# A change to a kernel

A Trainium2 kernel in raw Bass. Each change is traced through the code before it is run; then its result is given, and at the end why.

## The inputs

From the reference program:

~~~python
kernel_name = 'mk_adj_seq_d2_adj_r2_1f9991'
~~~

The reference program's inputs, by name, type and shape:

~~~text
x: float32 [16, 512, 256]
adj: int32 [16, 512, 512]
L0_gnn_Wq: float32 [2, 128, 256]
L0_gnn_bq: float32 [2, 128]
L0_gnn_Wk: float32 [2, 128, 256]
L0_gnn_bk: float32 [2, 128]
L0_gnn_Wc: float32 [2, 256, 256]
L0_gnn_ln_g: float32 [2, 256]
L0_gnn_ln_b: float32 [2, 256]
L1_gnn_Wq: float32 [256, 256]
L1_gnn_bq: float32 [256]
L1_gnn_Wk: float32 [256, 256]
L1_gnn_bk: float32 [256]
L1_gnn_Wv: float32 [256, 256]
L1_gnn_bv: float32 [256]
L1_gnn_Wo: float32 [256, 256]
L1_gnn_bo: float32 [256]
L1_gnn_gamma: float32 [256]
L1_gnn_beta: float32 [256]
~~~

## The kernel

This version passes the check below. Parts that the changes do not touch are left out, as marked.

~~~python
from contextlib import ExitStack
import concourse.bass as bass
from concourse import mybir
P = 128
NB, N, D = 16, 512, 256
F = 128
H, HD = 8, 32
NT = N // P
DC = D // P
LN_EPS = 1e-5
L0_SCALE = float(F) ** -0.5
L1_SCALE = float(HD) ** -0.5
MASKED = -1e30
ALL_MASKED = 1e28
BIG = 3e38
LOOP_SLOTS = [("H", 2, "i"), ("L", 1, "i+1"), ("H", 3, "i"), ("H", 4, "i"), ("H", 5, "i"), ("L", 0, "i+2"),
              ("H", 6, "i"), ("H", 7, "i"), ("H", 0, "i+1"), ("H", 1, "i+1")]
LOOPS = NB - 2
TAIL_SLOTS = ([("H", 2, "i"), ("L", 1, "i+1")] + [("H", h, "i") for h in range(3, 8)]
              + [("H", h, "i+1") for h in range(8)])
AHEAD = 3
LOOP_JOBS = [
    ("V", 1, "i", 0, (0, 1)),
    ("X", 0, "i+2", 0, (0, 2)),
    ("M", None, "i+2", 0, (3,)),
    ("QK", 1, "i+2", 0, (4, 5)),
    ("AV", 1, "i+1", 1, (6, 7, 8, 9)),
    ("OG", 1, "i", 0, (11, 13, 16)),
    ("N", None, "i+1", 1, (11,)),
    ("M", None, "i+2", 1, (11,)),
    ("R", None, "i", 0, (13,)),
    ("X2", 0, "i+1", 0, (14, 15)),
    ("XW", 0, "i+2", 0, (16, 18)),
    ("QH", 0, "i+1", 0, (20, 21)),
    ("AV", 0, "i+2", 0, (22, 24, 24, 25)),
    ("QH", 0, "i+1", 1, (26, 28)),
    ("N", None, "i+2", 0, (27,)),
    ("X", 1, "i+2", 1, (29, 29)),
    ("R", None, "i", 1, (31,)),
    ("OG", 0, "i", 1, (31, 33, 34)),
    ("QK", 1, "i+2", 1, (32, 32)),
    ("XW", 1, "i+2", 1, (35, 39)),
    ("WO", 0, "i", 0, (37, 37)),
]
PRO_BLOCKS = [
    ([("L", 0, 0)], [("X", 0, 0, 0), ("S", 1, 0, 0), ("QK", 0, 0, 0)],
     [("XW", 1, 0, 0, (0, 0)), ("W", None, 0, 1, (1,)), ("AV", 0, 0, 0, (2, 3, 3, 3)), ("N", None, 0, 0, (3,))]),
    ([("L", 1, 0)], [("X", 1, 0, 1), ("QK", 0, 0, 1)],
     [("M", None, 1, 0, (0,)), ("XW", 1, 0, 1, (0, 0)), ("W", None, 0, 2, (1,)), ("AV", 0, 0, 1, (2, 3, 3, 3)), ("X", 1, 1, 0, (3, 3)), ("N", None, 0, 1, (3,)), ("M", None, 1, 1, (3,)),
      ("X2", 0, 0, 0, (3, 3)), ("QK", 1, 1, 0, (3, 3)), ("QH", 0, 0, 0, (3, 3)), ("XW", 1, 1, 0, (3, 3)),
      ("QH", 0, 0, 1, (3, 3))]),
    ([("L", 0, 1), ("H", 0, 0), ("H", 1, 0)], [],
     [("AV", 1, 1, 0, (2, 3, 4, 4)), ("N", None, 1, 0, (5,)),
      ("X", 1, 1, 1, (7, 7)), ("QK", 0, 1, 1, (9, 9)), ("XW", 1, 1, 1, (10, 11))]),
]
TAIL_JOBS = [
    ("V", 0, "i", 0, (0, 0)),
    ("AV", 1, "i+1", 1, (6, 8, 8, 9)),
    ("R", None, "i", 0, (10,)),
    ("N", None, "i+1", 1, (11,)),
    ("OG", 1, "i", 0, (11, 12, 14)),
    ("X2", 0, "i+1", 0, (13, 13)),
    ("QH", 0, "i+1", 0, (15, 16)),
    ("QH", 1, "i+1", 1, (18, 19)),
    ("OG", 1, "i", 1, (26, 28, 29)),
    ("R", None, "i", 1, (26,)),
    ("V", 0, "i+1", 0, (30, 31)),
    ("WO", 0, "i", 0, (33, 35)),
    ("R", None, "i+1", 0, (42,)),
    ("OG", 0, "i+1", 0, (43, 45, 48)),
    ("R", None, "i+1", 1, (59,)),
    ("OG", 0, "i+1", 1, (59, 59, 59)),
    ("WO", 1, "i+1", 0, (59, 59)),
]
PARTS = {"AV": 4, "OG": 3, "R": 1, "N": 1, "S": 1, "W": 1, "M": 1}
DVE_TILES, LAST_DVE_TILES = (3,), (1, 3)
def graph_attention(nc, x, adj, l0, l1, out):
    fp32, fp16, bf16, i32 = mybir.dt.float32, mybir.dt.float16, mybir.dt.bfloat16, mybir.dt.int32
    ALU, ACT = mybir.AluOpType, mybir.ActivationFunctionType
# ... lines 80 to 83 left out
    with ctx:
        def sb(name, shape, dt=fp32):
            return ctx.enter_context(nc.sbuf_tensor(name, shape, dt))
        def sem(name):
            return ctx.enter_context(nc.semaphore(name))
# ... lines 89 to 94 left out
        wo1 = sb("wo1", [P, DC, D])
        bq0 = sb("bq0", [P, 2])
        bk0 = sb("bk0", [P, 2])
        bq1 = sb("bq1", [P, DC])
        bk1 = sb("bk1", [P, DC])
        gain_c = sb("gain_c", [P, 2, DC])
        shift_c = sb("shift_c", [P, 2, DC])
        bx1 = sb("bx1", [P, D], fp16)
        mean_64 = sb("mean_64", [P, P], fp16)
        bv1 = sb("bv1", [P, D])
        gain = sb("gain", [P, 3, D])
        shift = sb("shift", [P, 3, D])
# ... lines 107 to 117 left out
        kt0 = sb("kt0", [P, 2, N], fp16)
        xw = sb("xw", [P, 2, NT, D], fp16)
        pt_l = sb("pt_l", [P, 2, NT, N], fp16)
        y_l = sb("y_l", [P, NT, D])
        xt2 = sb("xt2", [P, 2, DC, N], fp16)
        parts = sb("parts", [P, DC, 4, N], fp16)
        stack = sb("stack", [P, H, 2, N], fp16)
        v1 = sb("v1", [P, NT, D])
        pt_h = sb("pt_h", [P, 4, NT, N])
        rb = sb("rb", [P, N])
# ... lines 128 to 138 left out
        r_h = sb("r_h", [P, 4, NT])
        r_wide = ot[:, 1].rearrange("p (t h d) -> p t h d", t=NT, h=4)
        stats = {s: sb(f"stats_{s}", [P, NT, 6]) for s in "LF"}
        moments = {s: sb(f"moments_{s}", [P, NT, 2]) for s in "LF"}
        minus_mean = {s: sb(f"minus_mean_{s}", [P, NT]) for s in "LF"}
        var_eps = {s: sb(f"var_eps_{s}", [P, NT]) for s in "LF"}
        rstd = {s: sb(f"rstd_{s}", [P, NT]) for s in "LF"}
        shift_wide = rb[:].rearrange("p (l c n) -> p l c n", l=2, c=DC)
        bo1 = ot[:, 1, 0:D]
        adj_spare = mask_h[:].rearrange("p t n -> p (t n)").bitcast(i32).rearrange("p (t n) -> p t n", t=2)
        raw_flat = pt_h[:].rearrange("p h t n -> p (h t n)")
        raw, at = {}, 0
        for name, width in (("wq0", 2 * DC * F), ("wk0", 2 * DC * F), ("wc0", 2 * DC * D),
                            ("wq1", DC * D), ("wk1", DC * D), ("wv1", DC * D)):
            raw[name] = raw_flat[:, at:at + width]
            at += width
        ps_s = [ctx.enter_context(nc.psum_tensor(f"ps_s{n}", [P, N], fp32)) for n in range(2)]
        ps_t = [ctx.enter_context(nc.psum_tensor(f"ps_t{n}", [P, NT, P], fp32)) for n in range(2)]
        ps_j = [[ctx.enter_context(nc.psum_tensor(f"ps_j{a}{h}", [P, N], fp32)) for h in range(2)]
                for a in range(2)]
        bounce = nc.dram_tensor("bounce", [DC, 4, HD, 4, N], fp16).ap()
        weights_in = sem("weights_in")
        ident_zero, ident_in, half_in = sem("ident_zero"), sem("ident_in"), sem("half_in")
        mean_in, bo_added, bx1_hi = sem("mean_in"), sem("bo_added"), sem("bx1_hi")
        pt_lo_ready, xw_hi = sem("pt_lo_ready"), sem("xw_hi")
        x_in, adj_in = sem("x_in"), sem("adj_in")
        mask0_ready, mask1_ready = sem("mask0_ready"), sem("mask1_ready")
        maskh_ready = [sem(f"maskh{r}_ready") for r in range(NT)]
        scores_done, masked, exps = sem("scores_done"), sem("masked"), sem("exps")
        transposed, copied_act, copied_dve = sem("transposed"), sem("copied_act"), sem("copied_dve")
        done = {j: sem(f"{j}_done") for j in
                ("X", "QK", "AV", "XW", "X2", "Q", "K", "V", "O", "RB", "WO")}
        xt_hi, qk_hi, xt2_hi = sem("xt_hi"), sem("qk_hi"), sem("xt2_hi")
        xt_ready, qk_ready, xw_ready = sem("xt_ready"), sem("qk_ready"), sem("xw_ready")
        xt2_ready, v_ready = sem("xt2_ready"), sem("v_ready")
        weights0_in, biases_in, wide_ready = sem("weights0_in"), sem("biases_in"), sem("wide_ready")
        bias_sums, bias_ready = sem("bias_sums"), sem("bias_ready")
        scaled, weights_hi, weights_ready = sem("scaled"), sem("weights_hi"), sem("weights_ready")
        hi_ready = {j: sem(f"{j}_hi_ready") for j in "QK"}
        lo_ready = {j: sem(f"{j}_lo_ready") for j in "QK"}
        bounced = [sem(f"bounced{c}") for c in range(DC)]
        stacked = [sem(f"stacked{c}") for c in range(DC)]
        rinv_ready, r_l_ready = sem("rinv_ready"), sem("r_l_ready")
        sum_f_ready, r_h_ready, r_wide_ready = sem("sum_f_ready"), sem("r_h_ready"), sem("r_wide_ready")
        rb_ready, ot_ready = sem("rb_ready"), sem("ot_ready")
        y_ready = {s: sem(f"y_ready_{s}") for s in "LF"}
        stats_ready = {s: sem(f"stats_ready_{s}") for s in "LF"}
        aggregated = {s: sem(f"aggregated_{s}") for s in "LF"}
        moments_ready = {s: sem(f"moments_ready_{s}") for s in "LF"}
        rstd_ready = {s: sem(f"rstd_ready_{s}") for s in "LF"}
        normed = {s: sem(f"normed_{s}") for s in "LF"}
        gained = {s: sem(f"gained_{s}") for s in "LF"}
        ln_done = {s: sem(f"ln_done_{s}") for s in "LF"}
        xres_ready, out_stored = sem("xres_ready"), sem("out_stored")
        last_rows, last_stored = sem("last_rows"), sem("last_stored")
        waits_passed = sem("waits_passed")
        FIRST = 2
        N_WEIGHTS0_IN = 2 + 3 + 3
        N_BIASES_IN = 5
        N_WEIGHTS_IN = 2 + 2 * 3
        def slots_before(i):
            return sum(len(slots) for slots, _, _ in PRO_BLOCKS) + len(LOOP_SLOTS) * i
        LAST_SLOTS = slots_before(LOOPS) + len(TAIL_SLOTS) - H
        def by_dve(q, r):
            return r in (LAST_DVE_TILES if isinstance(q, int) and q >= LAST_SLOTS else DVE_TILES)
        def copied(q, r):
            mine = [t for t in range(NT) if by_dve(q, t) == by_dve(q, r)]
            before = q * (len(DVE_TILES) if by_dve(q, r) else NT - len(DVE_TILES))
            if isinstance(q, int) and q >= LAST_SLOTS:
                more = (q - LAST_SLOTS) * (len(LAST_DVE_TILES) - len(DVE_TILES))
                before += more if by_dve(q, r) else -more
            return copied_dve if by_dve(q, r) else copied_act, before + mine.index(r) + 1
        def early(count, n):
            return isinstance(count, int) and count < n
        def settle(eng):
            eng.sem_inc(waits_passed, 1)
        def program(walk, loop):
            q, last = 0, []
            for n, (slots, pre, jobs) in enumerate(PRO_BLOCKS):
                after = ("H", 2, 0) if n == len(PRO_BLOCKS) - 1 else None
                walk(block(q, slots, pre=pre, jobs=jobs, last=last, after=after))
                q += len(slots)
                last += [row[:4] for row in (*pre, *jobs)]
            def named(rows, i):
                graph_of = {"i": i, "i+1": i + 1, "i+2": i + 2}
                return [tuple(graph_of.get(v, v) if isinstance(v, str) else v for v in row) for row in rows]
            def before_loop_body(i):
                return [("WO", 0, i - 1, 0), ("XW", 1, i + 1, 1)]
# ... lines 227 to 232 left out
        class block:
            def __init__(self, q0, slots, pre=(), jobs=(), last=(), before=False, after=None):
                self.q0, self.slots, self.before, self.after = q0, slots, before, after
                self.n = len(slots) * NT
                in_bank = {pair: (name, b, l) for name, pair, b, l in last if pair is not None}
                self.pre, self.jobs = [], {}
                for name, pair, b, l in pre:
# ... lines 240 to 246 left out
            def tile(self, k):
                s, r = k // NT, k % NT
                if s < len(self.slots):
                    return (self.q0 + s, r, *self.slots[s])
                return None if self.after is None else (self.q0 + s, r, *self.after)
            def tiles_at(self, k, ahead):
                first = not self.before and k == 0
                ks = range(0 if first else k + ahead, k + ahead + 1)
                return [t for t in map(self.tile, ks) if t is not None]
            def slot_of(self, kind, n, b):
                for s, (kind_, n_, b_) in enumerate(self.slots):
                    same_graph = b is b_ or (isinstance(b, int) and isinstance(b_, int) and b == b_)
                    if (kind_, n_) == (kind, n) and same_graph:
                        return self.q0 + s
                return self.q0 - 1
            def late_jobs(self, k):
                got = list(self.jobs.get(k - 1, ()))
                return got + (list(self.jobs.get(k, ())) if k >= self.n - 1 else [])
        PART_PAIRS = ((0, 0), (0, 1), (1, 0))
# ... lines 266 to 277 left out
        def _(sp):
            def load_adj(b, h):
                if not early(b, 1):
                    sp.wait_ge(mask0_ready, 2 * b + h)
                    settle(sp)
                dst = adj_spare if early(b, 1) and h == 1 else adj_t[:]
                sp.dma_start(dst, adj_v[b][:, 2 * h:2 * h + 2]).then_inc(adj_in, 16)
# ... lines 285 to 291 left out
            for name, src in (("wq1", l1["Wq"]), ("wk1", l1["Wk"]), ("wv1", l1["Wv"])):
                sp.dma_start(raw[name].rearrange("p (c e) -> p c e", c=DC),
                             src.rearrange("(c p) e -> p c e", p=P)).then_inc(weights0_in, 16)
            for dst, src in ((bq0, l0["bq"]), (bk0, l0["bk"]), (bq1, l1["bq"]), (bk1, l1["bk"])):
                sp.dma_start(dst[:], src).then_inc(biases_in, 16)
            load_adj(0, 0)
            load_adj(0, 1)
            sp.dma_start(bv1[:], l1["bv"].partition_broadcast(P)).then_inc(biases_in, 16)
            sp.dma_start(wo1[:], l1["Wo"].rearrange("(c p) e -> p c e", p=P)).then_inc(weights_in, 16)
            sp.dma_start(bo1, l1["bo"].partition_broadcast(P)).then_inc(weights_in, 16)
# ... lines 302 to 304 left out
            def load_x(b):
                sp.wait_ge(y_ready["L"], 2 * (2 * (b - 1) + 1))
                settle(sp)
                sp.dma_start(x0[:], x_v[b]).then_inc(x_in, 16)
            def copy_mask1(b):
                if not early(b, 1):
                    for r in range(NT):
                        sp.wait_ge(maskh_ready[r], 16 * b)
                        settle(sp)
                sp.wait_ge(mask0_ready, 2 * (b + 1))
                settle(sp)
                sp.dma_start(mask_a1[:], mask_a0[:]).then_inc(mask1_ready, 16)
            def copy_maskh(b, tiles, each):
                for r in range(NT):
                    sp.wait_ge(masked, tiles + each * (r + 1))
                    settle(sp)
                    sp.wait_ge(mask1_ready, 16 * (b + 1))
                    settle(sp)
                    sp.dma_start(mask_h[:, r], mask_a1[:, r]).then_inc(maskh_ready[r], 16)
            def stack_parts(c, b, tiles):
# ... lines 325 to 335 left out
                for s in range(4):
                    qa, ka = s // 2, 2 + s % 2
                    for dst, a in ((0, qa), (1, ka)):
                        sp.dma_start(stack[HD * s:HD * s + HD, 4 * c:4 * c + 4, dst, :],
                                     bounce[c, :, :, a, :].rearrange("g d n -> d g n")).then_inc(stacked[c], 16)
            load_adj(1, 0)
# ... lines 342 to 366 left out
        def _(pool):
# ... lines 368 to 373 left out
            def rstd_of(s, c):
                pool.wait_ge(moments_ready[s], c + 1)
                pool.tensor_tensor(rstd[s][:], var_eps[s][:], minus_half[:], ALU.pow).then_inc(rstd_ready[s], 1)
            def gain_and_shift(s, c, y, norm, dst):
                g = gain[:, norm:norm + 1, :].to_broadcast([P, NT, D])
                h = shift[:, norm:norm + 1, :].to_broadcast([P, NT, D])
                pool.tensor_tensor(dst[:], y[:], g, ALU.mult).then_inc(gained[s], 1)
                pool.wait_ge(gained[s], c + 1)
                pool.tensor_tensor(dst[:], dst[:], h, ALU.add).then_inc(ln_done[s], 1)
            def layer_norm_l0(b, l, dst):
                rstd_of("L", 2 * b + l)
                pool.wait_ge(normed["L"], 2 * b + l + 1)
                gain_and_shift("L", 2 * b + l, y_l, l, dst)
            def residual(b):
                pool.wait_ge(ln_done["L"], 2 * b + 2)
                settle(pool)
                pool.tensor_copy(y_f[:], x2[:]).then_inc(xres_ready, 1)
            def finish(b):
# ... lines 392 to 394 left out
                for t in range(NT):
                    last = pool.tensor_scalar(y_f[:, t], y_f[:, t], minus_mean["F"][:, t:t + 1],
                                              rstd["F"][:, t:t + 1], ALU.add, ALU.mult)
                last.then_inc(normed["F"], 1)
                pool.wait_ge(normed["F"], b + 1)
# ... lines 400 to 403 left out
            pool.wait_ge(weights_in, 16 * N_WEIGHTS_IN)
            pool.tensor_tensor(shift[:, 1], shift[:, 1], bo1, ALU.add).then_inc(bo_added, 1)
            pool.wait_ge(bo_added, 1)
            layer_norm_l0(0, 0, x1)
# ... lines 408 to 420 left out
        def _(pe):
            def bank(pair, half, before):
                name, b, l = before or (None, None, None)
                if name == "S":
                    pe.wait_ge(bias_ready, 1)
                if name == "X":
                    pe.wait_ge(xt_ready, 2 * (2 * b + l) + half + 1)
                if name == "QK":
                    pe.wait_ge(qk_ready, 2 * (2 * b + l) + half + 1)
                if name == "XW":
                    pe.wait_ge(xw_ready, 2 * (2 * b + l) + half + 1)
                if name == "AV":
                    pe.wait_ge(y_ready["L"], 2 * (2 * b + l) + half + 1)
# ... lines 434 to 460 left out
            def split_product(dst, lhs, rhs, chunks=DC, more=False):
                terms = [(a, c, e) for e in range(chunks) for a, c in PART_PAIRS]
                for n, (a, c, e) in enumerate(terms):
                    last = pe.matmul(dst, lhs(a, e), rhs(c, e), start=n == 0,
                                     stop=n == len(terms) - 1 and not more)
                return last
            def transposes(q, r, kind, n, b, before_last):
                pe.wait_ge(exps, NT * q + r + 1)
                if before_last is not None and before_last[2] == "L":
                    q_, r_, _, l, b_ = before_last
                    pe.wait_ge(pt_lo_ready, NT * (2 * b_ + l) + r_ + 1)
                if not early(NT * q + r, 2):
                    pe.wait_ge(*(copied(q, r - 2) if r >= 2 else copied(q - 1, r + 2)))
                for t in range(NT):
                    last = pe.transpose(ps_t[r % 2][:, t], probs[:, r, t * P:(t + 1) * P], ident[:])
                last.then_inc(transposed, 1)
            def job(name, pair, b, l, half, before, blk_):
                L = 2 * b + l
                if name == "S":
                    def shift_through(n, w, c0, shift_n):
                        for c in range(DC):
                            last = pe.matmul(ps_j[pair][1][:, n:n + 1], w(c)[:, c0:c0 + P],
                                             shift_c[:, shift_n, c:c + 1], start=c == 0, stop=c == DC - 1)
                        return last
                    bank(pair, 0, before)
                    bank(pair, 1, before)
                    pe.wait_ge(weights0_in, 16 * N_WEIGHTS0_IN)
                    pe.wait_ge(wide_ready, 1)
# ... lines 489 to 498 left out
                if name == "X":
# ... lines 500 to 503 left out
                    src = y_l if l else x0
                    out_bank = bank(pair, half, before)
                    for t in range(NT):
                        last = pe.transpose(out_bank[:, t * P:(t + 1) * P], src[:, t, half * P:(half + 1) * P], ident[:])
                    last.then_inc(done["X"], 1)
                if name == "X2":
                    if early(b, 1) and half == 0:
                        pe.wait_ge(weights_in, 16 * N_WEIGHTS_IN)
                    pe.wait_ge(normed["L"], 2 * b + 2)
                    out_bank = bank(pair, half, before)
                    for t in range(NT):
                        last = pe.transpose(out_bank[:, t * P:(t + 1) * P], y_l[:, t, half * P:(half + 1) * P], ident[:])
                    last.then_inc(done["X2"], 1)
                if name == "QK":
                    pe.wait_ge(xt_ready, 2 * L + 2)
                    if early(L, 2) and half == 0:
                        pe.wait_ge(weights_ready, L + 1)
                    out_bank = bank(pair, half, before)
                    w = (wq0, wk0)[half]
                    last = split_product(out_bank[:], lambda a, c: w[:, a, l, c], lambda a, c: xt[:, a, c])
                    last.then_inc(done["QK"], 1)
                if name == "AV":
                    r = half
                    pe.wait_ge(pt_lo_ready, NT * L + r + 1)
                    if r == 0:
                        pe.wait_ge(xw_ready, 2 * L + 2)
                    out_bank = bank(pair, r // 2, before if r % 2 == 0 else None)
                    at = (r % 2) * D
                    last = split_product(out_bank[:, at:at + D], lambda a, t: pt_l[:, a, t, r * P:(r + 1) * P],
                                         lambda a, t: xw[:, a, t], NT)
                    last.then_inc(done["AV"], 1)
                if name == "XW":
                    pe.wait_ge(xt_ready, 2 * L + 2)
                    out_bank = bank(pair, half, before)
                    for t in range(2):
                        at = (2 * half + t) * P
                        last = split_product(out_bank[:, t * D:(t + 1) * D], lambda a, c: xt[:, a, c, at:at + P],
                                             lambda a, c: wc0[:, a, l, c], more=l == 1)
                        if l == 1:
                            last = pe.matmul(out_bank[:, t * D:(t + 1) * D], mean_64[:], bx1[:],
                                             start=False, stop=True)
                    last.then_inc(done["XW"], 1)
                if name == "QH":
                    pe.wait_ge(xt2_ready, 2 * b + 2)
                    if early(b, 1) and half == 0:
                        pe.wait_ge(weights_ready, 3)
                    out_bank = bank(pair, half, before)
                    w = (wq1, wk1)[half]
                    last = split_product(out_bank[:], lambda a, c: w[:, a, c, l * P:(l + 1) * P],
                                         lambda a, c: xt2[:, a, c])
                    last.then_inc(done["QK"[half]], 1)
                if name == "V":
                    pe.wait_ge(xt2_ready, 2 * b + 2)
                    out_bank = bank(pair, half, before)
                    for t in range(2):
                        at = (2 * half + t) * P
# ... lines 560 to 562 left out
                if name == "OG":
                    g, r = l, half
                    if r < 2:
                        for tile in range(2 * r, 2 * r + 2):
                            pe.wait_ge(*copied(blk_.slot_of("H", 4 * g + 3, b), tile))
                        if r == 0:
                            pe.wait_ge(v_ready, 2 * b + 2)
                        out_bank = bank(pair, 0, before if r == 0 else None)
                        for t in range(NT):
                            for h in range(4):
                                col = (4 * g + h) * HD
                                last = pe.matmul(out_bank[h * HD:(h + 1) * HD, 2 * r * P:2 * (r + 1) * P],
                                                 v1[:, t, col:col + HD], pt_h[:, h, t, 2 * r * P:2 * (r + 1) * P],
                                                 start=t == 0, stop=t == NT - 1)
                        last.then_inc(done["O"], 1)
                    else:
                        pe.wait_ge(r_wide_ready, 2 * b + g + 1)
                        out_bank = bank(pair, 1, before)
                        for t in range(NT):
                            last = pe.transpose(out_bank[:, t * P:(t + 1) * P],
                                                r_wide[:, t].rearrange("p h d -> p (h d)"), ident[:])
                        last.then_inc(done["RB"], 1)
                if name == "WO":
                    pe.wait_ge(ot_ready, FIRST + 2 * b + 2)
                    out_bank = bank(pair, half, before)
                    for t in range(2):
                        at = (2 * half + t) * P
# ... lines 590 to 593 left out
            def walk(b_):
                for j in b_.pre:
                    job(*j, b_)
                for k in range(b_.n):
                    ahead = b_.tiles_at(k, AHEAD)
                    if k == 0 and not b_.before:
                        for t in ahead:
                            scores(*t)
                        ahead = []
                    transposes(*b_.tile(k), b_.tile(k - 2) if k >= 2 else None)
                    for t in ahead:
                        scores(*t)
                    for j in b_.jobs.get(k, ()):
                        job(*j, b_)
            pe.sem_inc(done["RB"], FIRST)
            pe.wait_ge(ident_in, 1)
            pe.wait_ge(mean_in, 1)
            program(walk, pe.Fori)
        @blk.scalar
        def _(act):
            def exp(q, r, kind, n, b):
                tile = NT * q + r
                act.wait_ge(masked, tile + 1)
                if not early(tile, 4):
                    act.wait_ge(transposed, tile - 3)
                nm, total = (nm_l, sum_l) if kind == "L" else (nm_h, sum_h)
                act.activation(probs[:, r], masked_s[:, r], ACT.Exp, bias=nm[:, n, r:r + 1], scale=-1.0,
                               accum_out=total[:, n, r:r + 1]).then_inc(exps, 1)
            def copy_tile(q, r, kind, n, b):
                act.wait_ge(transposed, NT * q + r + 1)
                dst = (pt_l[:, 0] if kind == "L" else pt_h[:, n % 4])[:, :, r * P:(r + 1) * P]
                act.activation(dst, ps_t[r % 2][:], ACT.Copy).then_inc(copied_act, 1)
            def job(name, pair, b, l, half, before, blk_):
                L = 2 * b + l
                if name == "S":
                    act.wait_ge(weights0_in, 16 * N_WEIGHTS0_IN)
                    for full, part in split_weights[0]:
                        act.activation(part(0), full, ACT.Copy).then_inc(weights_hi, 1)
                    act.wait_ge(biases_in, 16 * N_BIASES_IN)
                if name == "W":
                    act.wait_ge(scaled, l)
                    for full, part in split_weights[l]:
                        act.activation(part(0), full, ACT.Copy).then_inc(weights_hi, 1)
                if pair is None:
                    return
                bank = ps_j[pair][half % 2][:]
                if name == "X":
                    act.wait_ge(done["X"], 2 * L + half + 1)
                    act.activation(xt[:, 0, half], bank, ACT.Copy).then_inc(xt_hi, 1)
                if name == "X2":
                    act.wait_ge(done["X2"], 2 * b + half + 1)
                    act.activation(xt2[:, 0, half], bank, ACT.Copy).then_inc(xt2_hi, 1)
                if name == "QK":
                    act.wait_ge(done["QK"], 2 * L + half + 1)
                    dst, bias = ((qt0, bq0), (kt0, bk0))[half]
                    act.activation(dst[:, 0], bank, ACT.Identity, bias=bias[:, l:l + 1]).then_inc(qk_hi, 1)
                if name == "XW":
                    act.wait_ge(done["XW"], 2 * L + half + 1)
                    act.activation(xw[:, 0, 2 * half:2 * half + 2].rearrange("p t e -> p (t e)"), bank, ACT.Copy)\
                        .then_inc(xw_hi, 1)
                if name == "QH":
                    act.wait_ge(done["QK"[half]], DC * b + l + 1)
                    if not early(b, 1):
                        act.wait_ge(bounced[l], 16 * b)
                    bias = (bq1, bk1)[half]
                    act.activation(parts[:, l, 2 * half], bank, ACT.Identity, bias=bias[:, l:l + 1])\
                        .then_inc(hi_ready["QK"[half]], 1)
                if name == "OG" and half == 2:
                    g = l
                    act.wait_ge(done["RB"], FIRST + 2 * b + g + 1)
                    act.wait_ge(ot_ready, FIRST + 2 * b + g)
                    act.activation(rb[:], ps_j[pair][1][:], ACT.Copy).then_inc(rb_ready, 1)
            def walk(b_):
                for j in b_.pre:
                    job(*j, b_)
                for k in range(b_.n):
                    for t in b_.tiles_at(k, 1):
                        exp(*t)
                    copy_now(b_, k)
                    for j in b_.late_jobs(k):
                        job(*j, b_)
            def copy_now(b_, k):
                t = b_.tile(k)
                if not by_dve(*t[:2]):
                    copy_tile(*t)
            act.sem_inc(rb_ready, FIRST)
            program(walk, act.Fori)
        @blk.vector
        def _(dve):
            def mask(q, r, kind, n, b):
                tile = NT * q + r
                dve.wait_ge(scores_done, tile + 1)
                if not early(tile, 4):
                    dve.wait_ge(exps, tile - 3)
                if kind == "L":
                    if r == 0:
                        dve.wait_ge(*((mask1_ready, 16 * (b + 1)) if n else (mask0_ready, 2 * (b + 1))))
                    m, nm, scale = (mask_a0, mask_a1)[n], nm_l, L0_SCALE
                else:
                    if n == 0:
                        dve.wait_ge(maskh_ready[r], 16 * (b + 1))
                    m, nm, scale = mask_h, nm_h, L1_SCALE
                settle(dve)
                dve.tensor_tensor_reduce(out=masked_s[:, r], in0=ps_s[r % 2][:], in1=m[:, r], scale=-scale,
                                         scalar=BIG, op0=ALU.add, op1=ALU.min,
                                         accum_out=nm[:, n, r:r + 1]).then_inc(masked, 1)
            def copy_tile(q, r, kind, n, b):
                dve.wait_ge(transposed, NT * q + r + 1)
                dst = (pt_l[:, 0] if kind == "L" else pt_h[:, n % 4])[:, :, r * P:(r + 1) * P]
                dve.tensor_copy(dst, ps_t[r % 2][:]).then_inc(copied_dve, 1)
            def low_tile(q, r, kind, n, b):
                dve.wait_ge(transposed, NT * q + r + 1)
                dve.wait_ge(*copied(q, r))
                at = slice(r * P, (r + 1) * P)
                low_part(pt_l[:, 1, :, at], ps_t[r % 2][:], pt_l[:, 0, :, at], pt_lo_ready)
            def statistics(s, c, y, half):
                dve.wait_ge(y_ready[s], (FIRST if s == "F" else 0) + 2 * c + half + 1)
                for t in range(2 * half, 2 * half + 2):
                    last = dve.bn_stats(stats[s][:, t], y[:, t])
                last.then_inc(stats_ready[s], 1)
                if half == 1:
                    dve.wait_ge(stats_ready[s], 2 * c + 2)
                    settle(dve)
                    for t in range(NT):
                        last = dve.bn_aggr(moments[s][:, t], stats[s][:, t])
                    last.then_inc(aggregated[s], 1)
                    dve.wait_ge(aggregated[s], c + 1)
                    dve.tensor_scalar(minus_mean[s][:], moments[s][:, :, 0], -1.0, None, ALU.mult)
                    dve.tensor_scalar(var_eps[s][:], moments[s][:, :, 1], LN_EPS, None, ALU.add)\
                        .then_inc(moments_ready[s], 1)
            def low_part(dst, full, high, ready):
                dve.tensor_tensor(dst, full, high, ALU.subtract).then_inc(ready, 1)
            def low_weights(n):
                for m, (full, part) in enumerate(split_weights[n]):
                    dve.wait_ge(weights_hi, n * len(split_weights[n]) + m + 1)
                    last = dve.tensor_tensor(part(1), full, part(0), ALU.subtract)
                last.then_inc(weights_ready, 1)
            def make_mask(b, h):
                if h == 0 and not early(b, 1):
                    dve.wait_ge(mask1_ready, 16 * b)
                dve.wait_ge(adj_in, 16 * (2 * b + h + 1))
                settle(dve)
                src = adj_spare if early(b, 1) and h == 1 else adj_t[:]
                dve.tensor_scalar(mask_a0[:, 2 * h:2 * h + 2], src, 0.0, MASKED, ALU.is_equal,
                                  ALU.mult).then_inc(mask0_ready, 1)
            def job(name, pair, b, l, half, before, blk_):
                L = 2 * b + l
                if name == "S":
                    dve.wait_ge(weights0_in, 16 * N_WEIGHTS0_IN)
                    dve.tensor_copy(shift_wide, shift_c[:].unsqueeze(3).to_broadcast([P, 2, DC, P]))\
                        .then_inc(wide_ready, 1)
                    low_weights(0)
                    dve.wait_ge(biases_in, 16 * N_BIASES_IN)
                    dve.wait_ge(bias_sums, 1)
                    sums, wide_sums = ps_j[pair][1], ps_j[pair][0]
                    dve.tensor_tensor(bq0[:, 1:2], bq0[:, 1:2], sums[:, 0:1], ALU.add)
                    dve.tensor_tensor(bk0[:, 1:2], bk0[:, 1:2], sums[:, 1:2], ALU.add)
                    dve.tensor_tensor(bq1[:], bq1[:], sums[:, 2:4], ALU.add)
                    dve.tensor_tensor(bk1[:], bk1[:], sums[:, 4:6], ALU.add)
                    dve.tensor_copy(bx1[:], wide_sums[:, 0:D]).then_inc(bx1_hi, 1)
                    dve.wait_ge(bx1_hi, 1)
                    lower = slice(P // 2, P)
                    dve.tensor_tensor(bx1[lower], wide_sums[lower, 0:D], bx1[lower], ALU.subtract)
                    dve.tensor_tensor(bv1[:], bv1[:], wide_sums[:, D:2 * D], ALU.add).then_inc(bias_ready, 1)
                    make_mask(0, 0)
                    make_mask(0, 1)
                if name == "W":
                    names = ((("wq0", F), ("wk0", F), ("wc0", D)), (("wq1", D), ("wk1", D), ("wv1", D)))[l - 1]
                    first = DC if l == 1 else 0
                    for c in range(DC):
                        for raw_n, width in names:
                            w = raw[raw_n][:, (first + c) * width:(first + c + 1) * width]
                            last = dve.tensor_scalar(w, w, gain_c[:, l - 1, c:c + 1], None, ALU.mult)
                    last.then_inc(scaled, 1)
                    low_weights(l)
                if name == "M":
                    make_mask(b, l)
                if name in "SWM":
                    return
                if name == "N":
                    dve.wait_ge(rstd_ready["L"], L + 1)
                    for t in range(NT):
                        last = dve.tensor_scalar(y_l[:, t], y_l[:, t], minus_mean["L"][:, t:t + 1],
                                                 rstd["L"][:, t:t + 1], ALU.add, ALU.mult)
                    last.then_inc(normed["L"], 1)
                    return
                if name == "R":
                    g = l
                    G = 2 * b + g
                    dve.wait_ge(exps, NT * (blk_.slot_of("H", 4 * g + 3, b) + 1))
                    heads = slice(4 * g, 4 * g + 4)
                    dve.scalar_tensor_tensor(sum_f[:], nm_h[:, heads], ALL_MASKED, sum_h[:, heads],
                                             ALU.is_lt, ALU.mult).then_inc(sum_f_ready, 1)
                    dve.wait_ge(sum_f_ready, G + 1)
                    dve.reciprocal(r_h[:], sum_f[:]).then_inc(r_h_ready, 1)
                    dve.wait_ge(r_h_ready, G + 1)
                    dve.wait_ge(done["RB"], FIRST + G)
                    dve.tensor_copy(r_wide.rearrange("p t h d -> p h t d"),
                                    r_h[:].unsqueeze(3).to_broadcast([P, 4, NT, HD]))\
                        .then_inc(r_wide_ready, 1)
                    return
                bank = ps_j[pair][half % 2][:]
                two = bank.rearrange("p (t d) -> p t d", t=2)
                nts = slice(2 * half, 2 * half + 2)
                if name == "X":
                    dve.wait_ge(xt_hi, 2 * L + half + 1)
                    low_part(xt[:, 1, half], bank, xt[:, 0, half], xt_ready)
                if name == "X2":
                    dve.wait_ge(xt2_hi, 2 * b + half + 1)
                    low_part(xt2[:, 1, half], bank, xt2[:, 0, half], xt2_ready)
                if name == "QK":
                    dve.wait_ge(qk_hi, 2 * L + half + 1)
                    dst, bias = ((qt0, bq0), (kt0, bk0))[half]
                    dve.scalar_tensor_tensor(dst[:, 1], bank, bias[:, l:l + 1], dst[:, 0],
                                             ALU.add, ALU.subtract).then_inc(qk_ready, 1)
                if name == "XW":
                    dve.wait_ge(xw_hi, 2 * L + half + 1)
                    low_part(xw[:, 1, nts], two, xw[:, 0, nts], xw_ready)
                if name == "AV" and half % 2 == 1:
                    if half == 1:
                        dve.wait_ge(done["AV"], NT * L + 2)
                        dve.reciprocal(rinv_l[:], sum_l[:, l]).then_inc(rinv_ready, 1)
                        dve.wait_ge(rinv_ready, L + 1)
                        dve.scalar_tensor_tensor(r_l[:], nm_l[:, l], ALL_MASKED, rinv_l[:], ALU.is_lt,
                                                 ALU.mult).then_inc(r_l_ready, 1)
                        dve.wait_ge(r_l_ready, L + 1)
                        if not early(L, 1):
                            dve.wait_ge(ln_done["L"], L)
                        if l == 0:
                            dve.wait_ge(x_in, 16 * (b + 1))
                        else:
                            dve.wait_ge(ln_done["L"], 2 * b + 1)
                    dve.wait_ge(done["AV"], NT * L + half + 1)
                    src = x1 if l else x0
                    for t in range(2):
                        nt = half - 1 + t
                        last = dve.scalar_tensor_tensor(y_l[:, nt], ps_j[pair][half // 2][:, t * D:(t + 1) * D],
                                                        r_l[:, nt:nt + 1], src[:, nt], ALU.mult, ALU.add)
                    last.then_inc(y_ready["L"], 1)
                    statistics("L", L, y_l, half // 2)
                if name == "QH":
                    j = "QK"[half]
                    dve.wait_ge(hi_ready[j], DC * b + l + 1)
                    bias = (bq1, bk1)[half]
                    dve.scalar_tensor_tensor(parts[:, l, 2 * half + 1], bank, bias[:, l:l + 1],
                                             parts[:, l, 2 * half], ALU.add, ALU.subtract)\
                        .then_inc(lo_ready[j], 1)
                if name == "V":
                    dve.wait_ge(done["V"], 2 * b + half + 1)
                    dve.tensor_tensor(v1[:, nts], two, bv1[:].unsqueeze(1).to_broadcast([P, 2, D]), ALU.add)\
                        .then_inc(v_ready, 1)
                if name == "OG" and half == 2:
                    g = l
                    dve.wait_ge(done["O"], 2 * (2 * b + g + 1))
                    dve.wait_ge(rb_ready, FIRST + 2 * b + g + 1)
                    dve.tensor_tensor(ot[:, g], ps_j[pair][0][:], rb[:], ALU.mult).then_inc(ot_ready, 1)
                if name == "WO":
                    dve.wait_ge(done["WO"], 2 * b + half + 1)
                    dve.wait_ge(xres_ready, b + 1)
                    dve.tensor_tensor(y_f[:, nts], two, y_f[:, nts], ALU.add).then_inc(y_ready["F"], 1)
                    statistics("F", b, y_f, half)
            def walk(b_):
                for j in b_.pre:
                    job(*j, b_)
                for k in range(b_.n):
                    for t in b_.tiles_at(k, 2):
                        mask(*t)
                    t = b_.tile(k)
                    if by_dve(*t[:2]):
                        copy_tile(*t)
                    if t[2] == "L":
                        low_tile(*t)
                    for j in b_.late_jobs(k):
                        job(*j, b_)
            dve.sem_inc(y_ready["F"], FIRST)
            dve.sem_inc(ot_ready, FIRST)
            program(walk, dve.Fori)
            dve.wait_ge(weights_in, 16 * N_WEIGHTS_IN)
            dve.wait_ge(moments_ready["F"], NB)
            for t in range(NT):
                dve.scalar_tensor_tensor(y_f[:, t], y_f[:, t], minus_mean["F"][:, t:t + 1], gain[:, 2],
                                         ALU.add, ALU.mult).then_inc(normed["F"], 1)
            dve.wait_ge(rstd_ready["F"], NB)
            for t in range(NT):
                dve.wait_ge(normed["F"], NB - 1 + t + 1)
                dve.scalar_tensor_tensor(y_f[:, t], y_f[:, t], rstd["F"][:, t:t + 1], shift[:, 2],
                                         ALU.mult, ALU.add).then_inc(last_rows, 1)
def kernel(**inputs):
    import numpy as _np
# ... lines 883 to 887 left out
    def dram(name, a):
        a = _np.ascontiguousarray(a)
        arrays[name] = a
        return nc.dram_tensor(name, a.shape, _mybir.dt.from_np(a.dtype), kind="ExternalInput").ap()
    def arr(name):
        return _np.asarray(inputs[name])
# ... lines 894 to 918 left out
    out = nc.dram_tensor("out_dram", arrays["x_dram"].shape, _mybir.dt.float32, kind="ExternalOutput").ap()
# ... lines 920 to 923 left out
~~~

## The check

Each version is built for the chip and then run in the instruction-level simulator with its race detector on. The run must end, and the outputs must be finite and agree with the reference within bounds. A version can fail by a data race, a semaphore race, a deadlock, NaN or inf, wrong values, a read of memory that it has not written, or a refusal by the build. The simulator fills memory that was never written with NaN and refuses most reads of bytes that still belong to an earlier tile.

## Change 1, to the kernel above

~~~diff
--- before.py
+++ after.py
@@ -8,9 +8,10 @@
 NT = N // P
 DC = D // P
 LN_EPS = 1e-5
-L0_SCALE = float(F) ** -0.5
-L1_SCALE = float(HD) ** -0.5
-MASKED = -1e30
+L0_SCALE = float(F) ** -0.5 / 256
+L1_SCALE = float(HD) ** -0.5 / 256
+MASKED = -1e33
+UP = 16.0
 ALL_MASKED = 1e28
 BIG = 3e38
 LOOP_SLOTS = [("H", 2, "i"), ("L", 1, "i+1"), ("H", 3, "i"), ("H", 4, "i"), ("H", 5, "i"), ("L", 0, "i+2"),
@@ -173,6 +174,7 @@
         xt2_ready, v_ready = sem("xt2_ready"), sem("v_ready")
         weights0_in, biases_in, wide_ready = sem("weights0_in"), sem("biases_in"), sem("wide_ready")
         bias_sums, bias_ready = sem("bias_sums"), sem("bias_ready")
+        bias_added = sem("bias_added")
         scaled, weights_hi, weights_ready = sem("scaled"), sem("weights_hi"), sem("weights_ready")
         hi_ready = {j: sem(f"{j}_hi_ready") for j in "QK"}
         lo_ready = {j: sem(f"{j}_lo_ready") for j in "QK"}
@@ -628,12 +630,12 @@
                 if name == "S":
                     act.wait_ge(weights0_in, 16 * N_WEIGHTS0_IN)
                     for full, part in split_weights[0]:
-                        act.activation(part(0), full, ACT.Copy).then_inc(weights_hi, 1)
+                        act.activation(part(0), full, ACT.Copy, scale=UP).then_inc(weights_hi, 1)
                     act.wait_ge(biases_in, 16 * N_BIASES_IN)
                 if name == "W":
                     act.wait_ge(scaled, l)
                     for full, part in split_weights[l]:
-                        act.activation(part(0), full, ACT.Copy).then_inc(weights_hi, 1)
+                        act.activation(part(0), full, ACT.Copy, scale=UP).then_inc(weights_hi, 1)
                 if pair is None:
                     return
                 bank = ps_j[pair][half % 2][:]
@@ -649,7 +651,8 @@
                     act.activation(dst[:, 0], bank, ACT.Identity, bias=bias[:, l:l + 1]).then_inc(qk_hi, 1)
                 if name == "XW":
                     act.wait_ge(done["XW"], 2 * L + half + 1)
-                    act.activation(xw[:, 0, 2 * half:2 * half + 2].rearrange("p t e -> p (t e)"), bank, ACT.Copy)\
+                    act.activation(xw[:, 0, 2 * half:2 * half + 2].rearrange("p t e -> p (t e)"), bank, ACT.Copy,
+                                   scale=1 / UP)\
                         .then_inc(xw_hi, 1)
                 if name == "QH":
                     act.wait_ge(done["QK"[half]], DC * b + l + 1)
@@ -726,7 +729,7 @@
             def low_weights(n):
                 for m, (full, part) in enumerate(split_weights[n]):
                     dve.wait_ge(weights_hi, n * len(split_weights[n]) + m + 1)
-                    last = dve.tensor_tensor(part(1), full, part(0), ALU.subtract)
+                    last = dve.scalar_tensor_tensor(part(1), full, UP, part(0), ALU.mult, ALU.subtract)
                 last.then_inc(weights_ready, 1)
             def make_mask(b, h):
                 if h == 0 and not early(b, 1):
@@ -749,11 +752,14 @@
                     dve.tensor_tensor(bq0[:, 1:2], bq0[:, 1:2], sums[:, 0:1], ALU.add)
                     dve.tensor_tensor(bk0[:, 1:2], bk0[:, 1:2], sums[:, 1:2], ALU.add)
                     dve.tensor_tensor(bq1[:], bq1[:], sums[:, 2:4], ALU.add)
-                    dve.tensor_tensor(bk1[:], bk1[:], sums[:, 4:6], ALU.add)
-                    dve.tensor_copy(bx1[:], wide_sums[:, 0:D]).then_inc(bx1_hi, 1)
+                    dve.tensor_tensor(bk1[:], bk1[:], sums[:, 4:6], ALU.add).then_inc(bias_added, 1)
+                    dve.wait_ge(bias_added, 1)
+                    for bias in (bq0, bk0, bq1, bk1):
+                        dve.tensor_scalar(bias[:], bias[:], UP, None, ALU.mult)
+                    dve.tensor_scalar(bx1[:], wide_sums[:, 0:D], UP, None, ALU.mult).then_inc(bx1_hi, 1)
                     dve.wait_ge(bx1_hi, 1)
                     lower = slice(P // 2, P)
-                    dve.tensor_tensor(bx1[lower], wide_sums[lower, 0:D], bx1[lower], ALU.subtract)
+                    dve.scalar_tensor_tensor(bx1[lower], wide_sums[lower, 0:D], UP, bx1[lower], ALU.mult, ALU.subtract)
                     dve.tensor_tensor(bv1[:], bv1[:], wide_sums[:, D:2 * D], ALU.add).then_inc(bias_ready, 1)
                     make_mask(0, 0)
                     make_mask(0, 1)
@@ -808,7 +814,8 @@
                                              ALU.add, ALU.subtract).then_inc(qk_ready, 1)
                 if name == "XW":
                     dve.wait_ge(xw_hi, 2 * L + half + 1)
-                    low_part(xw[:, 1, nts], two, xw[:, 0, nts], xw_ready)
+                    dve.scalar_tensor_tensor(xw[:, 1, nts], two, 1 / UP, xw[:, 0, nts], ALU.mult,
+                                             ALU.subtract).then_inc(xw_ready, 1)
                 if name == "AV" and half % 2 == 1:
                     if half == 1:
                         dve.wait_ge(done["AV"], NT * L + 2)
@@ -840,7 +847,8 @@
                         .then_inc(lo_ready[j], 1)
                 if name == "V":
                     dve.wait_ge(done["V"], 2 * b + half + 1)
-                    dve.tensor_tensor(v1[:, nts], two, bv1[:].unsqueeze(1).to_broadcast([P, 2, D]), ALU.add)\
+                    dve.scalar_tensor_tensor(v1[:, nts], two, 1 / UP, bv1[:].unsqueeze(1).to_broadcast([P, 2, D]),
+                                             ALU.mult, ALU.add)\
                         .then_inc(v_ready, 1)
                 if name == "OG" and half == 2:
                     g = l
~~~

### Trace

1. The diff, hunk by hunk.
 - Constants: `L0_SCALE` and `L1_SCALE` are divided by 256, `MASKED` goes to -1e33, and `UP = 16.0` is new.
 - A new semaphore, `bias_added`.
 - ACT `S` and `W`: the high weight parts are written with `scale=UP`.
 - ACT `XW`: the high part of `xw` is written with `scale=1 / UP`.
 - DVE `low_weights`: the low part becomes `full * UP - part(0)`.
 - DVE `S`: `bk1`'s add increments `bias_added`, a wait follows, then `bq0`, `bk0`, `bq1`, `bk1` are multiplied whole by `UP` in place. `bx1`'s high and low parts are scaled.
 - DVE `XW` and `V`: the evacuations multiply the PSUM bank by `1 / UP`.

2. Constants. Can the mask overflow or miss the threshold? `mask_h` is bitcast so that its 4×512 elements per partition become 2×512 int32, so its elements have 2 bytes. The old -1e30 could not be finite in fp16, so the type is bf16, which holds 1e33. For layer 0 the scaled magnitude is 1e33 × 0.0884 / 256 ≈ 3.45e29. For the heads it is 1e33 × 0.1768 / 256 ≈ 6.9e29. Both exceed `ALL_MASKED` = 1e28 and stay under `BIG` = 3e38, so `ALU.is_lt` still separates fully masked rows.

3. Score scaling. Q and K both use weights times 16, so their product carries 256, which the two scale constants remove. The biases must carry 16 as well, and the new loop supplies that factor. The first-layer bias column 0 needs it too, which is why `bias[:]` covers both columns of `bq0` and `bk0`.

4. Value paths. `XW` PSUM holds 16 × (x·wc0), and for l == 1 also `mean_64` times `bx1`, itself built at 16×. ACT writes bank/16 and DVE writes bank/16 minus that, so the sum is unscaled. `V` gives bank/16 + `bv1`, where `bv1` is left unscaled. These factors agree. A scalar immediate in these DVE operations and a scale on an ACT copy are forms the engines take: the Trainium skill's ScalarE page gives ACTIVATE an immediate scale. Each new DVE operation has one PSUM tensor input at most.

5. `low_weights`. It waits `weights_hi` to n × len + m + 1, as before, and reads the fp32 `full`, which ACT only read. Nothing moves here. `last.then_inc(weights_ready, 1)` still comes at its end, so for n = 0 the instruction that raises `weights_ready` to 1 is ahead of every bias instruction of job `S` on DVE's queue.

6. Same-engine order inside `S`. The additions write `bq0[:, 1:2]`, `bk0[:, 1:2]`, `bq1`, `bk1`; the multiplications then read them. `dve.wait_ge(bias_added, 1)` follows the fourth add, and VectorE's queue is strict FIFO, so its completion covers the earlier adds. `bx1` has its own wait on `bx1_hi`. The read-after-write inside the engine is closed.

7. Other engines' reads of the bias tiles. Formerly `S` wrote only column 1 of `bq0` and `bk0`; column 0 came from the DMA and stayed untouched. Now `dve.tensor_scalar(bias[:], bias[:], UP, None, ALU.mult)` also writes column 0. Who reads column 0 first? In prologue block 0 the pre jobs are X, S, QK, all for b = 0, l = 0. ACT's QK job, half 0, runs `act.activation(dst[:, 0], bank, ACT.Identity, bias=bias[:, l:l + 1])` with l = 0, thus `bq0[:, 0:1]`; half 1 reads `bk0[:, 0:1]`.

8. Is that read ordered after the multiply? ACT in `S` waits `weights0_in` and `biases_in`, both DMA counts. In QK it waits `done["QK"]` at 1, then 2. PE's QK needs `xt_ready` ≥ 2, met by DVE's job X, which comes before S, and `weights_ready` ≥ 1, raised inside S by an instruction ahead of the bias work (step 5).

9. Does PE's bank wait help? QK uses pair 0, while S uses pair 1. The occupant of pair 0 before QK is X, and `bank` then asks `xt_ready` 1 and 2. Only `if name == "S"` waits `bias_ready`, and that belongs to pair 1, whose next user is `("XW", 1, 0, 0, (0, 0))`, after the pre jobs. Part of `bank`, of `block.__init__` and of PE's S body is left out; the printed pair numbers and waits put no `bias_ready` in QK's path.

10. Timing of the two sides. PE's S must supply `bias_sums` before DVE adds the sums. PE then proceeds to QK's 6 matmuls of half 0 without any DVE signal later than `weights_ready`. Meanwhile DVE issues four adds, waits `bias_added`, and then multiplies `bq0`. ACT's read after `done["QK"]` = 1 and DVE's write to `bq0[:, 0:1]` have no semaphore between them in either direction. The same holds for `bk0[:, 0:1]` in half 1. This is an unordered read and write of the same SBUF bytes; an ACT read that came early would also pair an unscaled bias in the high part with a scaled one in DVE's low part.

11. Could DVE's own QK job be at fault too? It follows S on the same queue. `make_mask` and `bx1_hi` waits lie between, so the multiplies are past by then. Its `dve.wait_ge(qk_hi, ...)` orders DVE after ACT only for the later subtraction, not for the multiply.

12. Later reads: `bq0[:, 1:2]` is used by L = 1's QK, and `bq1`/`bk1` by QH. Those come after XW on pair 1, whose PE bank wait needs `bias_ready`; that semaphore is raised by the `bv1` add, issued after every multiply. PE's order and `done` then carry it to ACT. Only column 0, in the first QK, is exposed.

13. Weighing. The arithmetic is consistent and no wait becomes unreachable: `bias_added` gets its single increment before its single wait. The missing order of step 10 exists on every schedule for a detector that works from semaphores, and it arises in the prologue, ahead of any output comparison. Wrong values would be a possible later effect only. The forecast is a data race on `bq0`/`bk0` column 0 between ACT's first QK and DVE's new multiply.

Verdict before the run: it fails with a data race (chance of passing: 6 in 100).

### Result

The version failed with a data race.

~~~text
RaceCondition: Single-core race (core 0)
READ(bq0) without proper synchronization with prior op WRITE(bq0) which is DVE instruction #11, but this READ is only synchronized with DVE instructions through #6.
Prior Instruction I-3986 : DVE TensorScalarPtr wait:S[bias_added]>=1 out=[dt.float32@bq0_set:[[2, 128], [1, 2]]] in=[dt.float32@bq0_set:[[2, 128], [1, 2]], 16] op0=AluOpType.mult reverse0=False op1=AluOpType.bypass reverse1=False apply_transpose=False is_tensor_scalar_addr=False is_scalar_tensor_tensor=False is_tensor_tensor_scan=False negate_second_output=False 
Current Instruction I-3075 : ACT Activation wait:S[QK_done]>=1 out=[dt.float16@qt0_set:[[1024, 128], [1, 512]]] in=[dt.float32@ps_j00_set:[[512, 128], [1, 512]], dt.float32@bq0_set:[[2, 128], [1, 1]], 1, 0] func=ActivationFunctionType.Identity  update:S[qk_hi]++1
~~~

## Trying a fix

Step 10 found this: DVE #11 is the new multiply of `bq0`, and I-3075 is ACT's first QK, ordered only through #6, likely the end of `low_weights(0)`. ACT needs `bias_ready` before half 0; its queue then covers `bk0` in half 1, without delaying PE.

~~~diff
--- before.py
+++ after.py
@@ -647,4 +647,6 @@
                     act.activation(xt2[:, 0, half], bank, ACT.Copy).then_inc(xt2_hi, 1)
                 if name == "QK":
+                    if early(L, 1) and half == 0:
+                        act.wait_ge(bias_ready, 1)
                     act.wait_ge(done["QK"], 2 * L + half + 1)
                     dst, bias = ((qt0, bq0), (kt0, bk0))[half]
~~~

`bias_ready` is raised by the `bv1` add, after all four multiplies, so both column 0 reads follow them. DVE reaches that add with ACT's `weights_hi` from S, the DMA counts and PE's `bias_sums`, none of which needs ACT's QK, so no cycle forms. The semaphore has one increment and count 1 is reachable. What remains is a hidden fault in the scaling or in a left-out line; the factors of 16 agree where printed. Chance of passing: 90 in 100.

The patched version passed the check.

The run confirms that one ACT wait cures the race; it was not run on a chip. It gives up the overlap of ACT's first `qt0` evacuation with DVE's bias work. PE's first QK matmuls wait for nothing new. PE's later waits on `qk_ready` depend on ACT's write, but DVE raised `qk_ready` only after job `S` before the patch as well; whether PE is ever delayed was not measured. The message bears out the guess about #6: the multiply of `bq0` is #11 and the four adds before it are #7 to #10, so #6 is the last subtraction of `low_weights(0)`. No run tested `bk0` separately.

## Why change 1 failed

A wait that covers a tile's DMA covers its reader only while the DMA is the last writer of those bytes. Before the change job `S` wrote only column 1 of `bq0` and `bk0`, so ACT's `act.wait_ge(biases_in, 16 * N_BIASES_IN)` protected the read of column 0. Once another engine writes those bytes as well, a read that needs the new value must also be ordered after that write, directly or through other waits.

A chip is exposed too: the skill's overview calls unsynchronized access by two engines a real hazard. An early read would take an unscaled bias; how often that would happen was not measured.

The trace in hindsight. The forecast was right. Steps 7 to 10 decided it. Step 9 leaned on partly left-out `bank` and `block.__init__`; the result settles that doubt, since no hidden wait protected the read. The pass of the patched version also bears out step 13: the arithmetic is consistent within the check's bounds, and no wait became unreachable.

To carry over. When a change extends an in-place update to columns that were previously written only by DMA, list every other engine's first read that needs the new value and check that it is ordered after the new write, directly or through other waits, not just after the DMA.
